# A change to a kernel

A Trainium2 kernel in raw Bass. Each change is traced through the code before it is run; then its result is given, and at the end why.

## The inputs

From the reference program:

~~~python
kernel_name = 'mk_adj_resnorm_d4_adj_r2_82d9f9'
~~~

The reference program's inputs, by name, type and shape:

~~~text
x: float32 [4096, 64]
adj: float32 [4096, 4096]
L0_gnn_weight: float32 [64, 64]
L0_gnn_bias: float32 [64]
L1_gnn_W1: float32 [64, 64]
L1_gnn_wih1: float32 [192, 64]
L1_gnn_whh1: float32 [192, 64]
L1_gnn_bih1: float32 [192]
L1_gnn_bhh1: float32 [192]
L1_gnn_W2: float32 [64, 64]
L1_gnn_wih2: float32 [192, 64]
L1_gnn_whh2: float32 [192, 64]
L1_gnn_bih2: float32 [192]
L1_gnn_bhh2: float32 [192]
L2_gnn_W: float32 [64, 64]
L3_gnn_W: float32 [64, 128]
~~~

## The kernel

This version passes the check below. Lines that stand in the diff are not repeated here, as marked.

~~~python
from contextlib import ExitStack
import concourse.bass as bass
from concourse import mybir
N, D = 4096, 64
P = 128
JB = N // P
GC = 512
G = N // GC
B = GC // P
Q = G // 2
JP = JB // 2
NLOAD = 16
MAX_NEIGH = 100
STEP = 128
KEEP = 127 * STEP
CUT = KEEP - MAX_NEIGH * STEP
SCALE = 256.0
EPS = 1e-5
LAYERS = 5
EARLY = JB - 2 * B
ALU = mybir.AluOpType
ACT = mybir.ActivationFunctionType
AX = mybir.AxisListType.X
F32, F16, BF16 = mybir.dt.float32, mybir.dt.float16, mybir.dt.bfloat16
FP8, I16 = mybir.dt.float8e4, mybir.dt.int16
def build(nc, a):
    with ExitStack() as ctx:
        def sb(name, shape, dt=F32):
            return ctx.enter_context(nc.sbuf_tensor(name, shape, dt))
        def ps(name, shape):
            return ctx.enter_context(nc.psum_tensor(name, shape, F32))
        def sem(name):
            return ctx.enter_context(nc.semaphore(name))
        adjT = sb("adjT", [P, Q, JB, 2 * GC], FP8)
        xm = sb("xm", [P, N])
        xrow = sb("xrow", [P, JB, D])
        hrow = sb("hrow", [P, JB, D])
        S = [sb(f"S{i}", [P, JB, 2 * D], F16) for i in range(2)]
        wgt = sb("wgt", [P, 2, 2, GC], I16)
        yT = sb("yT", [P, 2, GC])
        rz = sb("rz", [P, B, 2 * D])
        nn = sb("nn", [P, B, D])
        t1 = sb("t1", [P, B, D])
        t2 = sb("t2", [P, B, D])
        ts = sb("ts", [P, B, D])
        z = sb("z", [P, B, D])
        zc = sb("zc", [P, B, D])
        sq = sb("sq", [P, B, D])
        stat = sb("stat", [P, 3, 2 * B])
        rstd = sb("rstd", [P, 2 * B])
        mhalf = sb("mhalf", [P, JB])
        ones = sb("ones", [P, GC], BF16)
        cutw = sb("cutw", [P, P], BF16)
        degsum = sb("degsum", [P, JB])
        deg1 = sb("deg1", [P, JB])
        rdeg = sb("rdeg", [P, JB])
        scaleb = sb("scaleb", [P, B])
        dinv = sb("dinv", [P, JB])
        dinvS = sb("dinvS", [P, JB])
        consts = sb("consts", [P, 3 * P])
        tri = sb("tri", [P, P], BF16)
        fix = sb("fix", [P, P], BF16)
        eye8 = sb("eye8", [P, P], FP8)
        w_y = sb("w_y", [P, 4 * D])
        w_g = sb("w_g", [P, 2, 4 * D])
        w_m = t1[:, :, :].rearrange("p b d -> p (b d)").rearrange("p (l c) -> p l c", l=2)
        brow = rz[0:2, :, :].rearrange("p b d -> p (b d)").rearrange("p (l c) -> p l c", l=2)
        b16 = sb("b16", [34, 2, 4 * D], F16)
        bias0 = sb("bias0", [P, D])
        identity = consts[:, 2 * P:3 * P]
        Y = [ps(f"Y{c}", [P, GC]) for c in range(2)]
        both = ps("both", [P, 2, B, 4 * D])
        gates = [both[:, c, :, :] for c in range(2)]
        V = [both[:, 1, 2 * c:2 * c + 2, :].rearrange("p b d -> p (b d)") for c in range(2)]
        turn = [ps(f"turn{c}", [P, GC]) for c in range(2)]
        def rowsum(odd, half):
            return gates[odd][:, 2 * half, :].rearrange("p (b d) -> p b d", d=D)
        wide = [hrow[:, 2 * B * i:2 * B * (i + 1), :] for i in range(3)]
        picked = [rz[:, :, :], hrow[:, 6 * B:8 * B, :].rearrange("p b d -> p (b d)").rearrange("p (b c) -> p b c", c=P)]
        load = [sem(f"load{i}") for i in range(NLOAD)]
        small_in = sem("small_in")
        gate_zero = sem("gate_zero")
        gate_in = sem("gate_in")
        gate_prod = sem("gate_prod")
        gate_const = sem("gate_const")
        x_in = [sem(f"x_in{g}") for g in range(G)]
        consts_in = sem("consts_in")
        const_ready = sem("const_ready")
        bias_added = sem("bias_added")
        v_done = [sem(f"v_done{c}") for c in range(2)]
        w_ready = [sem(f"w_ready{c}") for c in range(2)]
        v_total = [sem(f"v_total{c}") for c in range(2)]
        deg_picked = [sem(f"deg_picked{c}") for c in range(2)]
        deg_in = sem("deg_in")
        deg_step = sem("deg_step")
        dinv_pow = sem("dinv_pow")
        dinv_ready = sem("dinv_ready")
        y_done = sem("y_done")
        y_half = sem("y_half")
        y0_out = [sem(f"y0_out{c}") for c in range(2)]
        y_out = sem("y_out")
        combined = sem("combined")
        sums_read = sem("sums_read")
        rz_ready = sem("rz_ready")
        n_in = sem("n_in")
        n_ready = sem("n_ready")
        chain = sem("chain")
        var_ready = sem("var_ready")
        rstd_ready = sem("rstd_ready")
        rows0_ready = sem("rows0_ready")
        rows_ready = sem("rows_ready")
        turned = sem("turned")
        xT_ready = sem("xT_ready")
        hi_ready = sem("hi_ready")
# ... lines 115 to 120 stand in the diff
        SMALL = 16 * 9
        CONSTS = 9
        block = ctx.enter_context(nc.Block())
        @block.sync
        def _(sp):
            for g in range(G - 1, -1, -1):
                blk = slice(g * B, (g + 1) * B)
                sp.dma_start(xrow[:, blk, :], a["xrow"][:, blk, :]).then_inc(x_in[g], 16)
            sp.dma_start(bias0[:, :], a["bias"].to_broadcast([P, D])).then_inc(small_in, 16)
            for half in range(2):
                rows = slice(half * D, (half + 1) * D)
                sp.dma_start(w_y[rows, 0:D], a["L2W"]).then_inc(small_in, 16)
                sp.dma_start(w_y[rows, D:2 * D], a["L3WT"][D:2 * D, :]).then_inc(small_in, 16)
                sp.dma_start(w_y[rows, 2 * D:3 * D], a["L3WT"][0:D, :]).then_inc(small_in, 16)
                sp.dma_start(w_y[rows, 3 * D:4 * D], a["w0"]).then_inc(small_in, 16)
            for l in range(2):
                for half in range(2):
                    sp.dma_start(w_m[D:P, l, half * D:(half + 1) * D], a[f"W{l + 1}T"]).then_inc(gate_in, 16)
            sp.wait_ge(gate_zero, 3)
            for l in range(2):
                for src, b, rows, at in (("whh", "bhh", slice(0, D), 3 * D), ("wih", "bih", slice(D, P), 2 * D)):
                    w, row = a[f"{src}{l + 1}T"], 1 if b == "bhh" else 0
                    sp.dma_start(w_g[rows, l, 0:2 * D], w[:, 0:2 * D]).then_inc(gate_in, 16)
# ... lines 144 to 153 stand in the diff
                pool.wait_ge(var_ready, n + 1)
                nc.gpsimd.tensor_tensor(rstd[:, 0:blocks], stat[:, 2, 0:blocks], mhalf[:, 0:blocks], ALU.pow)\
                    .then_inc(rstd_ready, 1)
            def split_rows(layer, g):
                blk = slice(g * B, (g + 1) * B)
                pool.wait_ge(rows_ready, (layer - 1) * G + g + 1)
                scale = dinvS[:, blk] if layer == 2 else scaleb[:, 0:B]
                pool.wait_ge(s_ready, (layer + 1) * G + g)
                rows = hrow if layer == 1 else xrow
# ... lines 163 to 169 stand in the diff
                for n in range(JP):
                    i = q * JP + n
                    if i >= NLOAD:
                        pool.wait_ge(load[i % NLOAD], 16 * (i // NLOAD))
                    jp = JP - 1 - n
                    pool.dma_start(adjT[:, q, 2 * jp:2 * jp + 2, :], a["adjT"][q, jp]).then_inc(load[i % NLOAD], 16)
                    if i == 6:
                        pool.wait_ge(const_ready, CONSTS)
                        pool.wait_ge(small_in, SMALL)
# ... lines 179 to 186 stand in the diff
            for g in range(G):
# ... lines 188 to 200 stand in the diff
                if layer == 0:
                    if g >= 2:
                        act.wait_ge(combined, g - 1)
# ... lines 204 to 213 stand in the diff
                nc.scalar.activation(xm[rows, g * GC:(g + 1) * GC], turn[g % 2][rows, :], ACT.Copy).then_inc(xT_ready, 1)
            def hi_of_rows(layer, g):
                blk = slice(g * B, (g + 1) * B)
                hi = S[(layer + 1) % 2][:, blk, 0:D]
                if layer == 2:
                    act.wait_ge(t_ready, G + g + 1)
                    nc.scalar.activation(hi, ts[:, :, :], ACT.Copy).then_inc(hi_ready, 1)
                else:
# ... lines 222 to 231 stand in the diff
                        act.wait_ge(v_done[c], q * JB + t + 1)
                        nc.scalar.activation(wgt[:, c, t % 2, :], V[c][:, :], ACT.Relu).then_inc(w_ready[c], 1)
                take_y(0, 2 * q)
            def gate(layer, g):
                e = layer * G + g
                act.wait_ge(combined, e + 1)
                if e > G:
                    act.wait_ge(rows_ready, e - G)
                nc.scalar.activation(rz[:, :, :], gates[g % 2][:, :, 0:2 * D], ACT.Sigmoid).then_inc(rz_ready, 1)
                act.wait_ge(n_in, e - G + 1)
                nc.scalar.activation(nn[:, :, :], t2[:, :, :], ACT.Tanh).then_inc(n_ready, 1)
            for layer in range(1, LAYERS):
                if layer in TURNS:
                    take_xT(layer, 0)
# ... lines 246 to 257 stand in the diff
        @block.vector
        def _(dve):
            steps = [0]
            def did(ins):
                steps[0] += 1
                ins.then_inc(chain, 1)
            def after():
                dve.wait_ge(chain, steps[0])
            def norm(n, z, zc, sq, dst, ready):
                blocks = z.shape[1]
                after()
                did(nc.vector.tensor_reduce(stat[:, 0, 0:blocks], z, AX, ALU.add))
                after()
                did(nc.vector.scalar_tensor_tensor(out=zc, in0=stat[:, 0, 0:blocks, None].to_broadcast([P, blocks, D]),
                                                   scalar=-1.0 / D, in1=z, op0=ALU.mult, op1=ALU.add))
                after()
                did(nc.vector.tensor_tensor(sq, zc, zc, ALU.mult))
                after()
                did(nc.vector.tensor_reduce(stat[:, 1, 0:blocks], sq, AX, ALU.add))
                after()
                nc.vector.tensor_scalar(stat[:, 2, 0:blocks], stat[:, 1, 0:blocks], 1.0 / D, EPS, ALU.mult, ALU.add)\
                    .then_inc(var_ready, 1)
                dve.wait_ge(rstd_ready, n + 1)
                nc.vector.tensor_tensor(dst, zc, rstd[:, 0:blocks, None].to_broadcast([P, blocks, D]), ALU.mult)\
                    .then_inc(ready, 1)
            def take_y(layer, g):
                e = layer * G + g
                if layer == 0:
                    dve.wait_ge(y_done, e + 1)
                    if g >= 2:
                        dve.wait_ge(combined, g - 1)
                    nc.vector.tensor_copy(yT[:, 1, :], Y[1][:, :]).then_inc(y0_out[1], 1)
                else:
                    dve.wait_ge(y_half, e - G + 1)
                    nc.vector.tensor_tensor(xm[D:P, g * GC:(g + 1) * GC], Y[e % 2][D:P, :], yT[D:P, e % 2, :], ALU.add)\
                        .then_inc(y_out, 1)
            def rows0(q):
                pair = xrow[:, 2 * q * B:(2 * q + 2) * B, :]
                if q == 0:
                    dve.wait_ge(bias_added, 1)
                dve.wait_ge(combined, 2 * q + 2)
                did(nc.vector.tensor_tensor(wide[0].rearrange("p (c b) d -> p c (b d)", c=2), gates[0][:, 0:4:2, :],
                                            pair.rearrange("p (c b) d -> p c (b d)", c=2), ALU.add))
                norm(q, wide[0], wide[1], wide[2], pair, rows0_ready)
            def pick_degree(q, c):
                dve.wait_ge(v_total[c], q + 1)
                nc.vector.tensor_tensor(picked[c], V[c][:, :].rearrange("p (b c) -> p b c", c=P),
                                        identity[:, None, :].to_broadcast([P, B, P]), ALU.mult)\
                    .then_inc(deg_picked[c], 1)
            def sum_degree(q):
                for c in range(2):
                    e = 2 * q + c
                    dve.wait_ge(deg_picked[c], q + 1)
                    nc.vector.tensor_reduce(degsum[:, e * B:(e + 1) * B], picked[c], AX, ALU.add).then_inc(deg_in, 1)
            def split_rows0(q):
                blk = slice(2 * q * B, (2 * q + 2) * B)
                dve.wait_ge(rows0_ready, q + 1)
                did(nc.vector.tensor_scalar(S[1][:, blk, 0:D], xrow[:, blk, :], SCALE, None, ALU.mult))
# ... lines 316 to 337 stand in the diff
                                    ALU.mult).then_inc(const_ready, 1)
            dve.wait_ge(gate_in, 16 * 20)
            nc.vector.tensor_scalar(w_g[0:D, :, :], w_g[0:D, :, :], 1.0 / SCALE, None, ALU.mult).then_inc(gate_const, 1)
# ... lines 341 to 357 stand in the diff
                nc.vector.tensor_scalar(deg1[:, :], degsum[:, :], -1.0 / STEP, 1.0 - CUT / STEP, ALU.mult, ALU.add)\
                    .then_inc(deg_step, 1)
                dve.wait_ge(deg_step, 1)
                nc.vector.reciprocal(rdeg[:, :], deg1[:, :]).then_inc(dinv_ready, 1)
            def gated(layer, g, old):
                e = layer * G + g
                dve.wait_ge(rz_ready, e - G + 1)
                did(nc.vector.tensor_tensor(t1[:, :, :], rz[:, :, 0:D], gates[g % 2][:, :, 3 * D:4 * D], ALU.mult))
                after()
                nc.vector.tensor_tensor(t2[:, :, :], t1[:, :, :], gates[g % 2][:, :, 2 * D:3 * D], ALU.add).then_inc(n_in, 1)
                dve.wait_ge(n_ready, e - G + 1)
                did(nc.vector.tensor_tensor(t1[:, :, :], old, nn[:, :, :], ALU.subtract))
                after()
                did(nc.vector.tensor_tensor(t2[:, :, :], t1[:, :, :], rz[:, :, D:2 * D], ALU.mult))
                after()
                did(nc.vector.tensor_tensor(z[:, :, :], t2[:, :, :], nn[:, :, :], ALU.add))
                after()
            degrees()
            for layer in range(1, LAYERS):
                if layer == 2:
# ... lines 378 to 386 stand in the diff
                    if layer == 1:
                        gated(1, g, xrow[:, blk, :])
                        nc.vector.tensor_scalar(hrow[:, blk, :], z[:, :, :], 0.0, None, ALU.max).then_inc(rows_ready, 1)
                        if 1 <= g < G - 1:
                            take_y(1, g + 1)
                        continue
                    if layer == 2:
                        gated(2, g, hrow[:, blk, :])
                        did(nc.vector.scalar_tensor_tensor(out=z[:, :, :], in0=z[:, :, :], scalar=0.0,
                                                           in1=xrow[:, blk, :], op0=ALU.max, op1=ALU.add))
                        if 1 <= g < G - 1:
                            take_y(2, g + 1)
                    if layer == 3:
                        dve.wait_ge(combined, e + 1)
                        nc.vector.tensor_tensor(t2[:, :, :], rowsum(g % 2, 0),
                                                dinv[:, blk, None].to_broadcast([P, B, D]), ALU.mult).then_inc(sums_read, 1)
                        dve.wait_ge(sums_read, g + 1)
# ... lines 404 to 416 stand in the diff
                n = TURNS[layer] + g
                if n >= 2:
                    pe.wait_ge(xT_ready, n - 1)
                if g < 2:
                    pe.wait_ge(s_ready, layer * G + g + 1)
                for b in range(B):
                    s, to = S[layer % 2][:, g * B + b, :], slice(b * P, (b + 1) * P)
                    if layer == 4:
                        mm = nc.tensor.matmul(turn[g % 2][:, to], s, eye8[:, :], start=True, stop=True)
                    else:
                        nc.tensor.matmul(turn[g % 2][0:D, to], s[:, 0:D], eye8[:, :], start=True, stop=False)
                        mm = nc.tensor.matmul(turn[g % 2][0:D, to], s[:, D:2 * D], eye8[:, :], start=False, stop=True)
                mm.then_inc(turned, 1)
            def combine(layer, g):
                e = layer * G + g
                if layer == 0:
                    pe.wait_ge(y0_out[g % 2], g // 2 + 1)
                    if g >= 2:
                        pe.wait_ge(rows0_ready, g // 2)
# ... lines 436 to 442 stand in the diff
                    pe.wait_ge(deg_picked[0], Q)
                    pe.wait_ge(deg_picked[1], Q)
                elif layer in (1, 2):
                    pe.wait_ge(n_in, e - G - 1)
                elif layer == 3 and g < 2:
# ... lines 448 to 455 stand in the diff
                    if layer in (1, 2):
                        l, to = layer - 1, gates[g % 2][:, b, :]
                        nc.tensor.matmul(to, ones[0:34, 0:P], b16[:, l, :], start=True, stop=False)
                        mm = nc.tensor.matmul(to, xm[:, c0:c0 + P], w_g[:, l, :], start=False, stop=True)
                    if layer == 3:
                        mm = nc.tensor.matmul(rowsum(g % 2, 0)[:, b, :], y, w_y[:, 0:D], start=True, stop=True)
                    if layer == 4:
                        nc.tensor.matmul(rowsum(g % 2, 0)[:, b, :], y, w_y[:, D:2 * D], start=True, stop=True)
                        mm = nc.tensor.matmul(rowsum(g % 2, 1)[:, b, :], xm[:, c0:c0 + P], w_y[:, 2 * D:3 * D],
                                              start=True, stop=True)
                mm.then_inc(combined, 1)
            def weigh(q, t, c):
                if t == 0 and q >= 1:
                    pe.wait_ge(y0_out[c], q)
                jb = JB - 1 - t
                if q == 0 and t % B == 0:
                    pe.wait_ge(s_ready, t // B + 1)
                mm = nc.tensor.matmul(Y[c][:, :], S[0][:, jb, :], wgt[:, c, t % 2, :].bitcast(BF16),
# ... lines 474 to 480 stand in the diff
                    if t % 2 == 0:
                        i = q * JP + t // 2
                        pe.wait_ge(load[i % NLOAD], 16 * (i // NLOAD + 1))
                    for c in range(2):
                        if t == 0:
                            if q >= 1:
                                pe.wait_ge(deg_picked[c], q)
# ... lines 488 to 493 stand in the diff
                        nc.tensor.matmul(V[c][:, :], tri[:, :], adj_tile(q, jb, c), start=False, stop=False,
# ... lines 495 to 512 stand in the diff
                    weigh(q, JB - 1, c)
            def product(layer, g, first, last):
                if first == last:
                    return
                if first == 0:
                    if layer == 1 and g < 2:
# ... lines 519 to 528 stand in the diff
                        for b in range(B):
                            mm = nc.tensor.matmul(Y[g % 2][:, b * P:(b + 1) * P], S[1][:, g * B + b, :], eye8[:, :],
# ... lines 531 to 541 stand in the diff
                if layer == 1:
                    combine(0, G - 2)
                combine(layer - 1, G - 1)
                first_two(layer, c, t)
                if layer in TURNS:
                    transpose_features(layer, 0)
                    transpose_features(layer, 1)
# ... lines 549 to 565 stand in the diff
    import concourse.bacc as bacc
    from concourse.bass_utils import run_bass_kernel_spmd
    def flat(v):
        return np.ascontiguousarray(v)
    x, adj = np.asarray(x), np.asarray(adj)
    behind = np.tril(np.ones((P, P), np.float32), -1)
    eye = np.eye(P, dtype=np.float32)
    tri = KEEP * eye - STEP * behind
    arrays = {
        "adjT": flat(adj.reshape(Q, 2 * GC, JP, 2, P).transpose(0, 2, 4, 3, 1)).reshape(Q, JP, P, 4 * GC),
        "xrow": flat(x.reshape(JB, P, D).transpose(1, 0, 2)),
        "consts": flat(np.concatenate([tri, -STEP - tri, eye], axis=1)),
        "w0": flat(L0_gnn_weight), "bias": flat(np.asarray(L0_gnn_bias).reshape(1, D)),
        "W1T": flat(np.asarray(L1_gnn_W1).T), "W2T": flat(np.asarray(L1_gnn_W2).T),
        "wih1T": flat(np.asarray(L1_gnn_wih1).T), "wih2T": flat(np.asarray(L1_gnn_wih2).T),
        "whh1T": flat(np.asarray(L1_gnn_whh1).T), "whh2T": flat(np.asarray(L1_gnn_whh2).T),
        "bih1": flat(np.asarray(L1_gnn_bih1).reshape(1, 3 * D)), "bhh1": flat(np.asarray(L1_gnn_bhh1).reshape(1, 3 * D)),
        "bih2": flat(np.asarray(L1_gnn_bih2).reshape(1, 3 * D)), "bhh2": flat(np.asarray(L1_gnn_bhh2).reshape(1, 3 * D)),
        "L2W": flat(L2_gnn_W), "L3WT": flat(np.asarray(L3_gnn_W).T),
    }
# ... lines 586 to 593 stand in the diff
~~~

## The check

Each version is built for the chip and then run in the instruction-level simulator with its race detector on. The run must end, and the outputs must be finite and agree with the reference within bounds. A version can fail by a data race, a semaphore race, a deadlock, NaN or inf, wrong values, a read of memory that it has not written, or a refusal by the build. The simulator fills memory that was never written with NaN and refuses most reads of bytes that still belong to an earlier tile.

## Change 1, to the kernel above

~~~diff
--- before.py
+++ after.py
@@ -84,6 +84,7 @@
         gate_prod = sem("gate_prod")
         gate_const = sem("gate_const")
         x_in = [sem(f"x_in{g}") for g in range(G)]
+        tri_in = sem("tri_in")
         consts_in = sem("consts_in")
         const_ready = sem("const_ready")
         bias_added = sem("bias_added")
@@ -115,6 +116,8 @@
         t_ready = sem("t_ready")
         s_ready = sem("s_ready")
         stored = sem("stored")
+        UNITS = [[(g * B, B) for g in range(G)] for _ in range(LAYERS)]
+        UNITS[-1][-1:] = [(JB - B, B // 2), (JB - B // 2, B // 2)]
         def adj_tile(q, jb, c):
             return adjT[:, q, jb, c * GC:(c + 1) * GC]
         TURNS = {1: 0, 2: G, 4: 2 * G}
@@ -144,10 +147,10 @@
                     sp.dma_start(w_g[rows, l, at:at + D], w[:, 2 * D:3 * D]).then_inc(gate_in, 16)
                     sp.dma_start(brow[row:row + 1, l, 0:2 * D], a[f"{b}{l + 1}"][:, 0:2 * D]).then_inc(gate_in, 16)
                     sp.dma_start(brow[row:row + 1, l, at:at + D], a[f"{b}{l + 1}"][:, 2 * D:3 * D]).then_inc(gate_in, 16)
-            for g in range(G):
-                sp.wait_ge(rows_ready, 3 * G + g + 1)
-                sp.dma_start(a["out"][g], xrow[:, g * B:(g + 1) * B, :]).then_inc(stored, 16)
-            sp.wait_ge(stored, 16 * G)
+            for u, (b0, nb) in enumerate(UNITS[-1]):
+                sp.wait_ge(rows_ready, 3 * G + u + 1)
+                sp.dma_start(a["out"][:, b0:b0 + nb, :], xrow[:, b0:b0 + nb, :]).then_inc(stored, 16)
+            sp.wait_ge(stored, 16 * len(UNITS[-1]))
         @block.gpsimd
         def _(pool):
             def root(n, blocks):
@@ -163,7 +166,7 @@
                 nc.gpsimd.tensor_tensor(ts[:, :, :], rows[:, blk, :], scale[:, :, None].to_broadcast([P, B, D]), ALU.mult)\
                     .then_inc(t_ready, 1)
                 pool.wait_ge(t_ready, (layer - 1) * G + g + 1)
-                pool.wait_ge(hi_ready, layer * G + g + 1)
+                pool.wait_ge(hi_ready, (layer - 1) * G + g + 1)
                 s = S[(layer + 1) % 2][:, blk, :]
                 nc.gpsimd.tensor_tensor(s[:, :, D:2 * D], ts[:, :, :], s[:, :, 0:D], ALU.subtract).then_inc(s_ready, 1)
             for q in range(Q):
@@ -179,8 +182,9 @@
                         pool.wait_ge(s_ready, G)
                         nc.gpsimd.tensor_tensor(xrow[:, :, :], xrow[:, :, :],
                                                 bias0[:, None, :].to_broadcast([P, JB, D]), ALU.add).then_inc(bias_added, 1)
-                    if q >= 1 and n == 13:
-                        root(q - 1, 2 * B)
+                    if q >= 2 and n == 13:
+                        root(q - 2, 2 * B)
+            root(Q - 2, 2 * B)
             root(Q - 1, 2 * B)
             pool.wait_ge(deg_step, 1)
             nc.gpsimd.tensor_tensor(dinv[:, :], deg1[:, :], mhalf[:, :], ALU.pow).then_inc(dinv_pow, 1)
@@ -188,13 +192,14 @@
                 split_rows(1, g)
             pool.wait_ge(dinv_ready, 2)
             for layer in (2, 3, 4):
-                for g in range(G):
-                    root(Q + (layer - 2) * G + g, B)
+                for g, (_, nb) in enumerate(UNITS[layer]):
+                    root(Q + (layer - 2) * G + g, nb)
                     if layer < 4:
                         split_rows(layer, g)
         @block.scalar
         def _(act):
-            act.dma_start(consts[:, :], a["consts"]).then_inc(consts_in, 16)
+            act.dma_start(consts[:, 0:P], a["consts"][:, 0:P]).then_inc(tri_in, 16)
+            act.dma_start(consts[:, P:3 * P], a["consts"][:, P:3 * P]).then_inc(consts_in, 16)
             def take_y(layer, g):
                 e = layer * G + g
                 act.wait_ge(y_done, e + 1)
@@ -204,10 +209,11 @@
                     nc.scalar.activation(yT[:, 0, :], Y[0][:, :], ACT.Copy).then_inc(y0_out[0], 1)
                     return
                 act.wait_ge(combined, e - 1)
+                nb = UNITS[layer][g][1]
                 if layer in (1, 2):
                     nc.scalar.activation(yT[D:P, e % 2, :], Y[e % 2][0:D, :], ACT.Copy).then_inc(y_half, 1)
                 else:
-                    nc.scalar.activation(yT[:, e % 2, :], Y[e % 2][:, :], ACT.Copy).then_inc(y_out, 1)
+                    nc.scalar.activation(yT[:, e % 2, 0:nb * P], Y[e % 2][:, 0:nb * P], ACT.Copy).then_inc(y_out, 1)
             def take_xT(layer, g):
                 act.wait_ge(turned, TURNS[layer] + g + 1)
                 rows = slice(0, P if layer == 4 else D)
@@ -222,10 +228,6 @@
                     act.wait_ge(rows_ready, (layer - 1) * G + g + 1)
                     rows = hrow if layer == 1 else xrow
                     nc.scalar.activation(hi, rows[:, blk, :], ACT.Copy, scale=SCALE).then_inc(hi_ready, 1)
-            for g in range(G - 1, -1, -1):
-                blk = slice(g * B, (g + 1) * B)
-                act.wait_ge(x_in[g], 16)
-                nc.scalar.activation(S[0][:, blk, 0:D], xrow[:, blk, :], ACT.Copy, scale=SCALE).then_inc(hi_ready, 1)
             for q in range(Q):
                 for t in range(JB):
                     for c in range(2):
@@ -246,12 +248,12 @@
                     take_xT(layer, 1)
                 take_y(layer, 0)
                 take_y(layer, 1)
-                for g in range(G):
+                for g in range(len(UNITS[layer])):
                     if layer in (1, 2):
                         gate(layer, g)
-                    if 1 <= g < G - 1:
-                        if layer in TURNS:
-                            take_xT(layer, g + 1)
+                    if 1 <= g < G - 1 and layer in TURNS:
+                        take_xT(layer, g + 1)
+                    if 1 <= g < len(UNITS[layer]) - 1:
                         take_y(layer, g + 1)
                     if layer < 4:
                         hi_of_rows(layer, g)
@@ -301,6 +303,8 @@
                 norm(q, wide[0], wide[1], wide[2], pair, rows0_ready)
             def pick_degree(q, c):
                 dve.wait_ge(v_total[c], q + 1)
+                if q >= 1:
+                    dve.wait_ge(deg_in, 2 * q)
                 nc.vector.tensor_tensor(picked[c], V[c][:, :].rearrange("p (b c) -> p b c", c=P),
                                         identity[:, None, :].to_broadcast([P, B, P]), ALU.mult)\
                     .then_inc(deg_picked[c], 1)
@@ -316,22 +320,26 @@
                 after()
                 nc.vector.scalar_tensor_tensor(out=S[1][:, blk, D:2 * D], in0=xrow[:, blk, :], scalar=SCALE,
                                                in1=S[1][:, blk, 0:D], op0=ALU.mult, op1=ALU.subtract).then_inc(s_ready, 2)
-            nc.vector.memset(w_g[:, :, :], 0.0).then_inc(gate_zero, 1)
-            nc.vector.memset(brow[:, :, :], 0.0).then_inc(gate_zero, 1)
-            nc.vector.memset(b16[:, :, :], 0.0).then_inc(gate_zero, 1)
-            nc.vector.memset(mhalf[:, :], -0.5).then_inc(const_ready, 1)
-            nc.vector.memset(scaleb[:, :], SCALE).then_inc(const_ready, 1)
             nc.vector.memset(cutw[:, :], -float(CUT) / P).then_inc(const_ready, 1)
             nc.vector.memset(ones[:, :], 1.0).then_inc(const_ready, 1)
+            nc.vector.memset(brow[:, :, :], 0.0).then_inc(gate_zero, 1)
+            nc.vector.memset(w_g[:, :, :], 0.0).then_inc(gate_zero, 1)
+            dve.wait_ge(tri_in, 16)
+            nc.vector.tensor_copy(tri[:, :], consts[:, 0:P]).then_inc(const_ready, 1)
             dve.wait_ge(consts_in, 16)
-            nc.vector.tensor_copy(tri[:, :], consts[:, 0:P]).then_inc(const_ready, 1)
             nc.vector.tensor_copy(fix[:, :], consts[:, P:2 * P]).then_inc(const_ready, 1)
-            nc.vector.tensor_copy(eye8[:, :], consts[:, 2 * P:3 * P], saturate=False).then_inc(const_ready, 1)
             for g in range(G - 1, -1, -1):
                 blk = slice(g * B, (g + 1) * B)
-                dve.wait_ge(hi_ready, G - g)
+                dve.wait_ge(x_in[g], 16)
+                did(nc.vector.tensor_scalar(S[0][:, blk, 0:D], xrow[:, blk, :], SCALE, None, ALU.mult))
+                after()
                 nc.vector.scalar_tensor_tensor(out=S[0][:, blk, D:2 * D], in0=xrow[:, blk, :], scalar=SCALE,
                                                in1=S[0][:, blk, 0:D], op0=ALU.mult, op1=ALU.subtract).then_inc(s_ready, 1)
+                if g == G - 1:
+                    nc.vector.memset(b16[:, :, :], 0.0).then_inc(gate_zero, 1)
+                    nc.vector.memset(mhalf[:, :], -0.5).then_inc(const_ready, 1)
+                    nc.vector.memset(scaleb[:, :], SCALE).then_inc(const_ready, 1)
+                    nc.vector.tensor_copy(eye8[:, :], consts[:, 2 * P:3 * P], saturate=False).then_inc(const_ready, 1)
             dve.wait_ge(small_in, SMALL)
             nc.vector.tensor_scalar(w_y[:, 0:3 * D], w_y[:, 0:3 * D], 1.0 / SCALE, None, ALU.mult).then_inc(const_ready, 1)
             nc.vector.tensor_scalar(w_y[:, 3 * D:4 * D], w_y[:, 3 * D:4 * D], 2.0 ** (127 - MAX_NEIGH) / SCALE, None,
@@ -341,17 +349,24 @@
             nc.vector.tensor_copy(b16[0:2, :, :], brow[:, :, :]).then_inc(gate_const, 1)
             dve.wait_ge(gate_const, 2)
             nc.vector.tensor_tensor(b16[32:34, :, :], brow[:, :, :], b16[0:2, :, :], ALU.subtract).then_inc(gate_const, 1)
-            dve.wait_ge(gate_prod, 1)
-            nc.vector.tensor_scalar(w_g[D:P, :, :], gates[0][D:P, 0:4:2, :], 1.0 / SCALE, None, ALU.mult).then_inc(gate_const, 1)
-            dve.wait_ge(gate_const, 4)
+            dve.wait_ge(gate_const, 3)
             for q in range(Q):
+                if q == Q - 1:
+                    rows0(q - 1)
+                    split_rows0(q - 1)
                 pick_degree(q, 0)
                 pick_degree(q, 1)
                 take_y(0, 2 * q + 1)
+                if q == 0:
+                    dve.wait_ge(gate_prod, 2)
+                    nc.vector.tensor_scalar(w_g[D:P, :, :], gates[0][D:P, 0:4:2, :], 1.0 / SCALE, None, ALU.mult).then_inc(gate_const, 1)
                 if q < Q - 1:
                     sum_degree(q)
-                rows0(q)
-                split_rows0(q)
+                if 1 <= q < Q - 1:
+                    rows0(q - 1)
+                    split_rows0(q - 1)
+            rows0(Q - 1)
+            split_rows0(Q - 1)
             def degrees():
                 sum_degree(Q - 1)
                 dve.wait_ge(deg_in, G)
@@ -378,9 +393,9 @@
                     dve.wait_ge(dinv_pow, 1)
                     nc.vector.tensor_scalar(dinvS[:, :], dinv[:, :], SCALE, None, ALU.mult).then_inc(dinv_ready, 1)
                     dve.wait_ge(dinv_ready, 2)
-                for g in range(G):
+                for g, (b0, nb) in enumerate(UNITS[layer]):
                     e = layer * G + g
-                    blk = slice(g * B, (g + 1) * B)
+                    blk = slice(b0, b0 + nb)
                     if layer in (1, 2) and g == 0:
                         take_y(layer, 0)
                         take_y(layer, 1)
@@ -404,13 +419,13 @@
                         did(nc.vector.tensor_tensor(z[:, :, :], t2[:, :, :], xrow[:, blk, :], ALU.add))
                     if layer == 4:
                         dve.wait_ge(combined, e + 1)
-                        did(nc.vector.tensor_tensor(t2[:, :, :], rowsum(g % 2, 0),
-                                                    rdeg[:, blk, None].to_broadcast([P, B, D]), ALU.mult))
+                        did(nc.vector.tensor_tensor(t2[:, 0:nb, :], rowsum(g % 2, 0)[:, 0:nb, :],
+                                                    rdeg[:, blk, None].to_broadcast([P, nb, D]), ALU.mult))
                         after()
-                        nc.vector.tensor_tensor(t1[:, :, :], t2[:, :, :], rowsum(g % 2, 1), ALU.add).then_inc(sums_read, 1)
+                        nc.vector.tensor_tensor(t1[:, 0:nb, :], t2[:, 0:nb, :], rowsum(g % 2, 1)[:, 0:nb, :], ALU.add).then_inc(sums_read, 1)
                         dve.wait_ge(sums_read, G + g + 1)
-                        did(nc.vector.tensor_tensor(z[:, :, :], t1[:, :, :], xrow[:, blk, :], ALU.add))
-                    norm(Q + (layer - 2) * G + g, z[:, :, :], zc[:, :, :], sq[:, :, :], xrow[:, blk, :], rows_ready)
+                        did(nc.vector.tensor_tensor(z[:, 0:nb, :], t1[:, 0:nb, :], xrow[:, blk, :], ALU.add))
+                    norm(Q + (layer - 2) * G + g, z[:, 0:nb, :], zc[:, 0:nb, :], sq[:, 0:nb, :], xrow[:, blk, :], rows_ready)
         @block.tensor
         def _(pe):
             def transpose_features(layer, g):
@@ -436,7 +451,7 @@
                 else:
                     pe.wait_ge(y_out, e - G + 1)
                 if layer in (1, 2, 4):
-                    pe.wait_ge(xT_ready, TURNS[layer] + g + 1)
+                    pe.wait_ge(xT_ready, TURNS[layer] + min(g + 1, G))
                 if layer == 1 and g == 0:
                     pe.wait_ge(rows0_ready, Q)
                 elif layer == 1 and g == 1:
@@ -448,8 +463,9 @@
                     pe.wait_ge(n_in, 2 * G - 1 + g)
                 elif layer >= 3:
                     pe.wait_ge(sums_read, e - 3 * G - 1)
-                for b in range(B):
-                    c0 = g * GC + b * P
+                b0, nb = UNITS[layer][g]
+                for b in range(nb):
+                    c0 = (b0 + b) * P
                     y = yT[:, g % 2, b * P:(b + 1) * P]
                     if layer == 0:
                         mm = nc.tensor.matmul(rowsum(0, g % 2)[:, b, :], y, w_y[:, 3 * D:4 * D], start=True, stop=True)
@@ -474,7 +490,7 @@
                                       start=(t == 0), stop=(t == JB - 1), skip_group_check=True)
                 if t == JB - 1:
                     mm.then_inc(y_done, 1)
-            pe.wait_ge(const_ready, CONSTS - 2)
+            pe.wait_ge(const_ready, 3)
             for q in range(Q):
                 for t in range(JB):
                     jb = JB - 1 - t
@@ -488,6 +504,8 @@
                             nc.tensor.matmul(V[c][:, :], cutw[:, :], ones[:, :], start=True, stop=False,
                                              skip_group_check=True)
                         else:
+                            if q == 0 and t == 1:
+                                pe.wait_ge(const_ready, 4)
                             pe.wait_ge(w_ready[c], q * JB + t)
                             nc.tensor.matmul(V[c][:, :], fix[:, :], adj_tile(q, jb + 1, c), start=False, stop=False,
                                              skip_group_check=True)
@@ -495,18 +513,20 @@
                                          skip_group_check=True).then_inc(v_done[c], 1)
                         if t >= 1:
                             weigh(q, t - 1, c)
-                    if q == 0 and t == 16:
-                        pe.wait_ge(gate_in, 16 * 20)
-                        for l in range(2):
-                            mm = nc.tensor.matmul(gates[0][:, 2 * l, :], w_m[D:P, l, :], w_g[D:P, l, :], start=True, stop=True)
-                        mm.then_inc(gate_prod, 1)
-                    if q >= 1 and t == 3:
-                        if q == 1:
-                            pe.wait_ge(const_ready, CONSTS)
-                            pe.wait_ge(gate_const, 4)
+                    if q == Q - 1 and t == 3:
                         combine(0, 2 * q - 2)
                         combine(0, 2 * q - 1)
+                if q == 0:
+                    pe.wait_ge(gate_in, 16 * 20)
+                if q == 1:
+                    pe.wait_ge(const_ready, CONSTS)
+                    pe.wait_ge(gate_const, 4)
                 for c in range(2):
+                    if q == 0:
+                        mm = nc.tensor.matmul(gates[0][:, 2 * c, :], w_m[D:P, c, :], w_g[D:P, c, :], start=True, stop=True)
+                        mm.then_inc(gate_prod, 1)
+                    elif q < Q - 1:
+                        combine(0, 2 * q - 2 + c)
                     pe.wait_ge(w_ready[c], (q + 1) * JB)
                     nc.tensor.matmul(V[c][:, :], fix[:, :], adj_tile(q, 0, c), start=False, stop=True,
                                      skip_group_check=True).then_inc(v_total[c], 1)
@@ -519,10 +539,13 @@
                         pe.wait_ge(y0_out[g], Q)
                     else:
                         pe.wait_ge(y_out, (layer - 1) * G + g - 1)
+                b0, nb = UNITS[layer][g]
+                q, c0 = b0 // (2 * B), b0 % (2 * B) * P
+                cols = adjT[:, q, :, c0:c0 + nb * P]
                 for jb in range(first, last):
                     if g < 2 and jb % B == 0:
                         pe.wait_ge(s_ready, layer * G + jb // B + 1)
-                    mm = nc.tensor.matmul(Y[g % 2][:, :], S[layer % 2][:, jb, :], adj_tile(g // 2, jb, g % 2),
+                    mm = nc.tensor.matmul(Y[g % 2][:, 0:nb * P], S[layer % 2][:, jb, :], cols[:, jb, :],
                                           start=(jb == 0), stop=(jb == JB - 1), skip_group_check=True)
                 if last == JB:
                     if layer == 3:
@@ -531,11 +554,13 @@
                                                   start=False, stop=True, skip_group_check=True)
                     mm.then_inc(y_done, 1)
             def first_two(layer, a, b):
-                for g, lo, hi, at in ((0, 0, EARLY, 0), (1, 0, EARLY, EARLY), (0, EARLY, JB, 2 * EARLY),
-                                      (1, EARLY, JB, JB + EARLY)):
-                    x, y = max(a, at), min(b, at + hi - lo)
-                    if x < y:
-                        product(layer, g, lo + x - at, lo + y - at)
+                at = 0
+                for lo, hi in ((0, EARLY), (EARLY, JB - B), (JB - B, JB)):
+                    for g in range(2):
+                        x, y = max(a, at), min(b, at + hi - lo)
+                        if x < y:
+                            product(layer, g, lo + x - at, lo + y - at)
+                        at += hi - lo
             for layer in range(1, LAYERS):
                 c, t = {1: (7, 48), 2: (9, 50), 3: (9, 50), 4: (5, 50)}[layer]
                 first_two(layer, 0, c)
@@ -549,17 +574,21 @@
                 first_two(layer, t, 62)
                 combine(layer, 0)
                 first_two(layer, 62, 64)
-                for g in range(2, G):
+                for g in range(2, len(UNITS[layer])):
                     c, t = {1: (9, 14), 2: (9, 14), 3: (5, 14), 4: (5, 14)}[layer]
                     if g == 2:
-                        c, t = {1: (16, 20), 2: (12, 18), 3: (8, 26), 4: (8, 12)}[layer]
+                        c, t = {1: (16, 20), 2: (16, 18), 3: (8, 26), 4: (8, 12)}[layer]
+                    if g == 3 and layer == 2:
+                        c, t = 20, 22
+                    if g == G and layer == 4:
+                        c, t = 10, 10
                     product(layer, g, 0, c)
                     combine(layer, g - 1)
                     product(layer, g, c, t)
-                    if layer in TURNS:
+                    if layer in TURNS and g < G:
                         transpose_features(layer, g)
                     product(layer, g, t, JB)
-            combine(LAYERS - 1, G - 1)
+            combine(LAYERS - 1, len(UNITS[-1]) - 1)
 def kernel(x, adj, L0_gnn_weight, L0_gnn_bias, L1_gnn_W1, L1_gnn_wih1, L1_gnn_whh1, L1_gnn_bih1, L1_gnn_bhh1,
            L1_gnn_W2, L1_gnn_wih2, L1_gnn_whh2, L1_gnn_bih2, L1_gnn_bhh2, L2_gnn_W, L3_gnn_W):
     import numpy as np
@@ -586,8 +615,8 @@
     nc = bacc.Bacc("TRN2", target_bir_lowering=False, num_devices=1)
     aps = {n: nc.dram_tensor(f"in_{n}", v.shape, mybir.dt.from_np(v.dtype), kind="ExternalInput").ap()
            for n, v in arrays.items()}
-    aps["out"] = nc.dram_tensor("out_rows", (G, P, B * D), F32, kind="ExternalOutput").ap()
+    aps["out"] = nc.dram_tensor("out_rows", (P, JB, D), F32, kind="ExternalOutput").ap()
     build(nc, aps)
     r = run_bass_kernel_spmd(nc, [{f"in_{n}": v for n, v in arrays.items()}], core_ids=[0])
     rows = r.results[0]["out_rows"]
-    return flat(rows.reshape(G, P, B, D).transpose(0, 2, 1, 3)).reshape(N, D)
+    return flat(rows.reshape(P, JB, D).transpose(1, 0, 2)).reshape(N, D)
~~~

### Trace

1. Hunks in order.
 - `tri_in`: new semaphore.
 - `UNITS`: block ranges per layer. The last layer gets nine units, ending (28,2),(30,2).
 - SP: nine stores instead of eight.
 - Pool: `hi_ready` threshold drops by G; `root(q - 2)` moves to q>=2; unit sizes in roots.
 - ACT: `consts` load split in two; the S[0] high-half loop removed; unit sizes and trip counts.
 - DVE: `pick_degree` waits on `deg_in`; memsets reordered; S[0] high half made here; `rows0` runs one trip later; the `w_g` product read moves; layer 4 uses nb.
 - PE: `const_ready` 3 then 4; gate product and layer-0 combines moved; `product` columns from `UNITS`; new `first_two` order; new c,t values.
 - Host: output is (P, JB, D).

2. `const_ready`. The DVE order is now cutw 1, ones 2, tri 3, fix 4, then inside `g == G - 1` mhalf 5, scaleb 6, eye8 7, then w_y 8 and 9. PE's wait for 3 covers cutw, ones and tri; `if q == 0 and t == 1` waits for 4 before the first `fix` matmul. All nine increments come from one engine, whose queue the Trainium skill gives as strict FIFO, so no other increment can meet an early count. eye8 and w_y are first used after `pe.wait_ge(const_ready, CONSTS)` at q==1, and CONSTS is still 9. The tri copy waits `tri_in`; fix, eye8 and `identity` follow `consts_in`. Both constant loads fill disjoint columns.

3. `gate_zero`. Three memsets still reach 3; b16 now comes after group 7 of S[0], which needs x_in[7]. Could SP block before sending it? SP issues all xrow loads before `sp.wait_ge(gate_zero, 3)`, so no cycle forms.

4. Removed ACT loop. Its waits were x_in[g], and its increments fed DVE. DVE now has `dve.wait_ge(x_in[g], 16)`, writes the high half, `after()`, then the low half and s_ready. weigh at t=0 reads jb=31 after s_ready 1, which is group 7, done first. Pool's in-place bias add waits s_ready G, so both xrow reads have ended. Remaining `hi_ready` increments start at layer 1, and Pool's `(layer - 1) * G + g + 1` gives 1 for layer 1 g 0 and 24 for layer 3 g 7. They match.

5. Gate product. After q==0's t loop PE waits gate_in 320 (4 w_m plus 16 others), then writes gates[0][:,0] and [:,2], one per c, each incrementing gate_prod. `both` is four banks: gates[0] has two, V[0] and V[1] the others. DVE reading V[0] therefore does not collide with the second product. DVE reads both products after gate_prod 2, following take_y(0,1), which needs y_done 2. PE reaches that without needing gate_const 4. The next writer of gates[0], combine(0,0), is behind `pe.wait_ge(gate_const, 4)`.
 picked[0] is rz, on which brow lies. The shortened `gate_const, 3` covers both reads of brow (increments 2 and 3), so pick_degree(0,0) cannot overwrite it early.

6. Delayed rows0, by trip.
 - q=0: picks, take_y(0,1), sums; no rows0.
 - PE, end of q=1: combine(0,0), combine(0,1), giving combined 2. DVE: picks, take_y(0,3) (combined 2), sum, rows0(0). ACT take_y(0,2) waits combined 1, so yT[:,0] is not overwritten under combine(0,0).
 - Pool: root(0) at q=2, n=13, after load 45 is issued; it waits var_ready 1. PE needs only loads below 32 for q=1, so root cannot starve it.
 - PE, end of q=2: combine(0,2) and (0,3) wait rows0_ready 1, from rows0(0). pick_degree(2,0) waits v_total 3 after that, and rows0(0) is earlier in DVE order. Then rows0(1) with combined 4; root(1) at load 61.
 - q=3: PE at t=3 needs load 49, already issued; combines 4 and 5 wait rows0_ready 2. DVE does rows0(2) on combined 6 before the picks; root(2) follows Pool's last loads, which wait only on load completions.
 - Layer 1: combine(0,6) and (0,7) wait rows0_ready 3; rows0(3) waits combined 8; root(3) follows.
 Every edge points backward.

7. Overlaps under the new order. wide covers hrow blocks 0-23, picked[1] blocks 24-31. pick_degree(1) waits deg_in 2, pick_degree(3) deg_in 6, all issued earlier. sum_degree(3) reads rz late: can ACT's sigmoid overwrite it? ACT gate(1,0) needs combine(1,0), which needs DVE's y_out from take_y(1,0), issued after `dve.wait_ge(deg_in, G)`. Ordered. Consecutive norms reuse wide and stat only after chain, rstd_ready and rows0_ready waits.

8. first_two. Positions are g0 0-24, g1 24-48, g0 48-52, g1 52-56, g0 56-60, g1 60-64: the last is 64, so nothing is lost. By 62 g0 is complete, so combine(layer,0) has y_done for g0; g1 ends at 64, keeping y_done order. Each g starts at jb=0 once and owns its bank. s_ready is tested at jb 24 and 28, both multiples of B; split_rows0 adds 2 for two groups. Split points at 7, 9 or 5 skip no test, since multiples of B inside each span are still visited.

9. Layer 4 tail. Unit 7: b0=28, q=3, columns 512:768. Unit 8: b0=30, columns 768:1024. product(4,8) waits y_out 24+7=31, so unit 6 has left Y[0]. take_y(4,8) waits y_done 41 and combined 39, so combine(4,6) has finished with yT[:,0]. combine(4,8) waits y_out 33, xT_ready 16+8, sums_read 15, which is layer 4 unit 6, the former reader of gates[0]. ACT takes units up to 8; transposes and take_xT stop at 7. c0=(30+b)*128 selects the right xm columns. product with c=t=10 returns through `first == last`.

10. DVE, Pool and SP use the same numbering: norm and root run to 28 with nb 2, var_ready 29. sums_read wait is 8+g+1. rows_ready ends at 33, and the last store waits 24+9. Layer 4's row operands are all [P, nb, D]. The output covers blocks 0-31, and the host transposes (P,JB,D) to rows correctly.

11. The new layer 2 split values only move combines within products whose S blocks are already ready; product(2,3) waits y_out 10, from take_y(2,1), independent of combine(2,1). No SBUF or PSUM tensor is added.

12. No fault survives. The riskiest new access is PE's gate product and layer-0 combines in gates[0] while DVE lags; `pe.wait_ge(gate_const, 4)` and `pe.wait_ge(rows0_ready, g // 2)` close it. Some unchanged lines are left out. The forecast is a pass.

Verdict before the run: it passes the check (chance of passing: 88 in 100).

### Result

The version passed the check.

## Why change 1 passed

A near version failed with a semaphore race:

~~~text
SemaphoreRace: DVE (I-1240) waits for semaphore $129 consts_in >= 16, which can be met by Activation (I-434) (incremented it to 16) and also by Activation (I-435) (incremented it to 32): on hardware the wait may pass after either.
~~~

From that version to this one:

~~~diff
--- before.py
+++ after.py
@@ -85,4 +85,5 @@
         gate_const = sem("gate_const")
         x_in = [sem(f"x_in{g}") for g in range(G)]
+        tri_in = sem("tri_in")
         consts_in = sem("consts_in")
         const_ready = sem("const_ready")
@@ -198,5 +199,5 @@
         @block.scalar
         def _(act):
-            act.dma_start(consts[:, 0:P], a["consts"][:, 0:P]).then_inc(consts_in, 16)
+            act.dma_start(consts[:, 0:P], a["consts"][:, 0:P]).then_inc(tri_in, 16)
             act.dma_start(consts[:, P:3 * P], a["consts"][:, P:3 * P]).then_inc(consts_in, 16)
             def take_y(layer, g):
@@ -303,4 +304,6 @@
             def pick_degree(q, c):
                 dve.wait_ge(v_total[c], q + 1)
+                if q >= 1:
+                    dve.wait_ge(deg_in, 2 * q)
                 nc.vector.tensor_tensor(picked[c], V[c][:, :].rearrange("p (b c) -> p b c", c=P),
                                         identity[:, None, :].to_broadcast([P, B, P]), ALU.mult)\
@@ -322,7 +325,7 @@
             nc.vector.memset(brow[:, :, :], 0.0).then_inc(gate_zero, 1)
             nc.vector.memset(w_g[:, :, :], 0.0).then_inc(gate_zero, 1)
+            dve.wait_ge(tri_in, 16)
+            nc.vector.tensor_copy(tri[:, :], consts[:, 0:P]).then_inc(const_ready, 1)
             dve.wait_ge(consts_in, 16)
-            nc.vector.tensor_copy(tri[:, :], consts[:, 0:P]).then_inc(const_ready, 1)
-            dve.wait_ge(consts_in, 32)
             nc.vector.tensor_copy(fix[:, :], consts[:, P:2 * P]).then_inc(const_ready, 1)
             for g in range(G - 1, -1, -1):
~~~

The break was easiest where the `consts` load became two DMAs, both issued from ACT with nothing between them. DVE consumes them separately: `tri` from `consts[:, 0:P]`, then `fix` and `eye8` from the remaining columns.

In the near version both loads incremented `consts_in`, and DVE waited for 16 before the `tri` copy and 32 before `fix`. The message names the wait: I-1240 asks for `consts_in >= 16`, which I-434 or I-435 may meet. A count of 16 therefore does not show that the `tri` columns have arrived.

The Trainium skill's DMA page states the deciding rule. Completion is not FIFO per issuing engine, and two DMAs in flight on one semaphore can fill each other's count, so in-flight DMAs that are waited for separately need separate semaphores. Program order on ACT does not help.

Here the first load increments `tri_in`, and `dve.wait_ge(tri_in, 16)` stands before the `tri` copy. The second increments `consts_in`, and `dve.wait_ge(consts_in, 16)` stands before `fix`. Each semaphore has one printed producer that supplies exactly 16, so each wait names one transfer. The other line that differs, `dve.wait_ge(deg_in, 2 * q)` in `pick_degree`, does not bear on this message. Before the change one DMA filled all of `consts`, so its single wait was sound.

On a chip the near version could copy a partly loaded `tri`; that is not run.

The trace in hindsight. The forecast was right. Step 11 is too narrow where it says that the layer 2 split values only move combines: for `g == 3` t goes from 14 to 22, so `transpose_features(2, 3)` moves as well, which did no harm.

Step 2 decided the place the near version breaks: "The tri copy waits `tri_in`; fix, eye8 and `identity` follow `consts_in`." It paired each load with its own wait but did not say why sharing one counter would fail, and step 12 ranked the gate product and the layer-0 combines as riskiest instead.

The pass agrees with the counts in steps 6 and 9 for the simulator only. Step 12's remark that some unchanged lines are left out is mistaken: every gap marked in the listing stands in the diff.

To carry over. When one DMA is split into two that are consumed separately, check that each early wait counts a semaphore that no other transfer increments, unless that increment is ordered after the wait or after the increments it counts, because issue order on one queue does not order completions.
